# A change to a kernel

A Trainium2 kernel in Tile. Each change is traced through the code before it is run; then its result is given, and at the end why.

## The reference

~~~python
import numpy as np
import jax
import jax.numpy as jnp
def _softmax(x, axis=-1):
    return jax.nn.softmax(x, axis=axis)
def _gelu(x):
    return jax.nn.gelu(x, approximate=True)
def _silu(x):
    return jax.nn.silu(x)
def _sigmoid(x):
    return jax.nn.sigmoid(x)
def _layernorm(x, axis=-1, eps=1e-05):
    m = jnp.mean(x, axis=axis, keepdims=True)
    v = jnp.var(x, axis=axis, keepdims=True)
    return (x - m) / jnp.sqrt(v + eps)
def _scatter_add(tgt, idx, src, axis=0):
    return tgt.at[idx].add(src)
def _segment_sum(src, seg, n):
    return jax.ops.segment_sum(src, seg, n)
kernel_name = 'mk_prb_d1_jaxref_r4_58ec1c'
def setup_inputs(seed: int=0):
    np.random.seed(seed)
    _w = jnp.asarray
    def _L0_attn_setup():
        import jax, jax.numpy as jnp
        import numpy as np
        NUM_HEADS = 16
        D_MODEL = 256
        HEAD_DIM = D_MODEL // NUM_HEADS
        EPS = 1e-06
        def _feature_map(x):
            return jax.nn.elu(x) + 1.0
        key = jax.random.key(seed)
        ks = jax.random.split(key, 9)
        B, S, D = (4, 2048, D_MODEL)
        scale = 1.0 / np.sqrt(D)
        inputs_q = jax.random.normal(ks[0], (B, S, D), dtype=jnp.float32)
        Wq = jax.random.normal(ks[1], (D, D), dtype=jnp.float32) * scale
        Wk = jax.random.normal(ks[2], (D, D), dtype=jnp.float32) * scale
        Wv = jax.random.normal(ks[3], (D, D), dtype=jnp.float32) * scale
        Wo = jax.random.normal(ks[4], (D, D), dtype=jnp.float32) * scale
        bq = jnp.zeros((D,), jnp.float32)
        bk = jnp.zeros((D,), jnp.float32)
        bv = jnp.zeros((D,), jnp.float32)
        bo = jnp.zeros((D,), jnp.float32)
        return {'inputs_q': inputs_q, 'Wq': Wq, 'bq': bq, 'Wk': Wk, 'bk': bk, 'Wv': Wv, 'bv': bv, 'Wo': Wo, 'bo': bo}
    _L0_attn_in = _L0_attn_setup()
    def _L0_ffn_setup():
        import jax, jax.numpy as jnp
        import numpy as np
        MODEL_DIM = 256
        HIDDEN = 512
        NUM_GROUPS = 2
        EXPERTS_PER_GP = 4
        NUM_EXPERTS = NUM_GROUPS * EXPERTS_PER_GP
        TOP_K = 2
        B, T = (2, 512)
        def _swiglu(x):
            a, b = jnp.split(x, 2, axis=-1)
            return jax.nn.silu(a) * b
        key = jax.random.key(seed)
        ks = jax.random.split(key, 7)
        s = 0.02
        return {'x': jax.random.normal(ks[0], (B, T, MODEL_DIM), jnp.float32), 'w_in': jax.random.normal(ks[1], (HIDDEN * 2, MODEL_DIM), jnp.float32) * s, 'w_out': jax.random.normal(ks[2], (MODEL_DIM, HIDDEN), jnp.float32) * s, 'w1': jax.random.normal(ks[3], (HIDDEN * 2, MODEL_DIM), jnp.float32) * s, 'w2': jax.random.normal(ks[4], (NUM_EXPERTS, MODEL_DIM, HIDDEN), jnp.float32) * s, 'wg': jax.random.normal(ks[5], (NUM_GROUPS, MODEL_DIM), jnp.float32) * s, 'we': jax.random.normal(ks[6], (NUM_EXPERTS, MODEL_DIM), jnp.float32) * s, 'gb': jnp.zeros((NUM_GROUPS,), jnp.float32), 'eb': jnp.zeros((NUM_EXPERTS,), jnp.float32)}
    _L0_ffn_in = _L0_ffn_setup()
    _d = {'L0_attn_inputs_q': _L0_attn_in['inputs_q'], 'L0_attn_Wq': _L0_attn_in['Wq'], 'L0_attn_bq': _L0_attn_in['bq'], 'L0_attn_Wk': _L0_attn_in['Wk'], 'L0_attn_bk': _L0_attn_in['bk'], 'L0_attn_Wv': _L0_attn_in['Wv'], 'L0_attn_bv': _L0_attn_in['bv'], 'L0_attn_Wo': _L0_attn_in['Wo'], 'L0_attn_bo': _L0_attn_in['bo'], 'L0_ffn_w_in': _L0_ffn_in['w_in'], 'L0_ffn_w_out': _L0_ffn_in['w_out'], 'L0_ffn_w1': _L0_ffn_in['w1'], 'L0_ffn_w2': _L0_ffn_in['w2'], 'L0_ffn_wg': _L0_ffn_in['wg'], 'L0_ffn_we': _L0_ffn_in['we'], 'L0_ffn_gb': _L0_ffn_in['gb'], 'L0_ffn_eb': _L0_ffn_in['eb']}
    _x0 = _d['L0_attn_inputs_q']
    _d['L0_attn_inputs_q'] = jax.random.normal(jax.random.fold_in(jax.random.key(seed), 1), (16, 512, 256), dtype=_x0.dtype)
    del _x0
    return _d
def reference(L0_attn_inputs_q, L0_attn_Wq, L0_attn_bq, L0_attn_Wk, L0_attn_bk, L0_attn_Wv, L0_attn_bv, L0_attn_Wo, L0_attn_bo, L0_ffn_w_in, L0_ffn_w_out, L0_ffn_w1, L0_ffn_w2, L0_ffn_wg, L0_ffn_we, L0_ffn_gb, L0_ffn_eb):
    def _L0_attn_ref(inputs_q, Wq, bq, Wk, bk, Wv, bv, Wo, bo):
        import jax, jax.numpy as jnp
        import numpy as np
        NUM_HEADS = 16
        D_MODEL = 256
        HEAD_DIM = D_MODEL // NUM_HEADS
        EPS = 1e-06
        def _feature_map(x):
            return jax.nn.elu(x) + 1.0
        B, S, D = inputs_q.shape
        H, Dh = (NUM_HEADS, HEAD_DIM)
        q = (inputs_q @ Wq + bq).reshape(B, S, H, Dh)
        k = (inputs_q @ Wk + bk).reshape(B, S, H, Dh)
        v = (inputs_q @ Wv + bv).reshape(B, S, H, Dh)
        q = _feature_map(q)
        k = _feature_map(k)
        kv = jnp.einsum('bkhd,bkhm->bhdm', k, v)
        out = jnp.einsum('bqhd,bhdm->bqhm', q, kv)
        normalizer = jnp.einsum('bqhd,bkhd->bqh', q, k)
        normalizer = jnp.maximum(normalizer, EPS)
        out = out / normalizer[..., None]
        out = out.reshape(B, S, D)
        return out @ Wo + bo
    def _L0_ffn_ref(x, w_in, w_out, w1, w2, wg, we, gb, eb):
        import jax, jax.numpy as jnp
        import numpy as np
        MODEL_DIM = 256
        HIDDEN = 512
        NUM_GROUPS = 2
        EXPERTS_PER_GP = 4
        NUM_EXPERTS = NUM_GROUPS * EXPERTS_PER_GP
        TOP_K = 2
        B, T = (2, 512)
        def _swiglu(x):
            a, b = jnp.split(x, 2, axis=-1)
            return jax.nn.silu(a) * b
        Bs, Ts, C = x.shape
        S = Bs * Ts
        flat = x.reshape(S, C)
        shared = _swiglu(flat @ w_in.T) @ w_out.T
        g_probs = jax.nn.softmax(flat @ wg.T + gb, axis=-1)
        g_idx = jnp.argmax(g_probs, axis=-1)
        e_logits = flat @ we.T + eb
        egid = jnp.arange(NUM_EXPERTS) // EXPERTS_PER_GP
        masked = jnp.where(g_idx[:, None] == egid[None, :], e_logits, -jnp.inf)
        e_probs = jax.nn.softmax(masked, axis=-1)
        g_prob = jnp.take_along_axis(g_probs, g_idx[:, None], axis=1)
        p_expert = e_probs * g_prob
        topv, topi = jax.lax.top_k(p_expert, TOP_K)
        w_se = jnp.zeros((S, NUM_EXPERTS), x.dtype).at[jnp.arange(S)[:, None], topi].add(topv)
        h = _swiglu(flat @ w1.T)
        routed = jnp.zeros_like(shared)
        for e in range(NUM_EXPERTS):
            routed = routed + h * w_se[:, e:e + 1] @ w2[e].T
        return (shared + routed).reshape(Bs, Ts, C)
    x = L0_attn_inputs_q
    xn = _layernorm(x, axis=-1)
    x = x + _L0_attn_ref(xn, L0_attn_Wq, L0_attn_bq, L0_attn_Wk, L0_attn_bk, L0_attn_Wv, L0_attn_bv, L0_attn_Wo, L0_attn_bo) + _L0_ffn_ref(xn, L0_ffn_w_in, L0_ffn_w_out, L0_ffn_w1, L0_ffn_w2, L0_ffn_wg, L0_ffn_we, L0_ffn_gb, L0_ffn_eb)
    return x
_drawn_inputs = setup_inputs
def setup_inputs(seed=0):
    import zlib
    import numpy as np
    out = dict(_drawn_inputs(seed))
    spreads = {'L0_attn_bq': (0.0, 2.0),
     'L0_attn_bk': (0.0, 2.0),
     'L0_attn_bv': (0.0, 0.8),
     'L0_attn_bo': (0.0, 0.8),
     'L0_ffn_gb': (0.0, 0.8),
     'L0_ffn_eb': (0.0, 0.8)}
    factors = {'L0_attn_Wq': 55.32,
     'L0_attn_Wk': 28.52,
     'L0_ffn_w1': 8.0,
     'L0_ffn_w2': 8.0,
     'L0_ffn_wg': 8.0,
     'L0_ffn_we': 8.0,
     'L0_attn_Wv': 8.0,
     'L0_attn_Wo': 5.575,
     'L0_ffn_w_in': 8.0,
     'L0_ffn_w_out': 8.0}
    for name, (base, spread) in spreads.items():
        noise = np.random.default_rng([zlib.crc32(name.encode()), seed]).standard_normal(out[name].shape)
        drawn = base * np.exp(spread * noise) if base else spread * noise
        out[name] = jnp.asarray(drawn.astype(out[name].dtype))
    for name, factor in factors.items():
        out[name] = (out[name] * factor).astype(out[name].dtype)
    return out
~~~

## The kernel

This version passes the check below.

~~~python
from contextlib import ExitStack
import concourse.bass as bass
import concourse.tile as tile
from concourse import mybir
from concourse._compat import with_exitstack
from concourse.bass import ts
from concourse.masks import make_identity
FP = mybir.dt.float32
AF = mybir.ActivationFunctionType
ALU = mybir.AluOpType
AX = mybir.AxisListType
P = 128
LN_EPS = 1e-5
ATT_EPS = 1e-6
@with_exitstack
def block_kernel(
    ctx: ExitStack,
    tc: tile.TileContext,
    x: bass.AP,
    wq: bass.AP,
    wk: bass.AP,
    wv: bass.AP,
    wo: bass.AP,
    bq: bass.AP,
    bk: bass.AP,
    bv: bass.AP,
    bo: bass.AP,
    w_in: bass.AP,
    w1: bass.AP,
    w_out: bass.AP,
    w2: bass.AP,
    wg: bass.AP,
    we: bass.AP,
    gb: bass.AP,
    eb: bass.AP,
    out: bass.AP,
):
    nc = tc.nc
    B, S, D = x.shape
    G = wg.shape[1]
    E = we.shape[1]
    EG = E // G
    HID = w_out.shape[0]
    DH = 16
    KD = D // P
    KH = HID // P
    NT = S // P
    assert G == 2 and EG == 4 and D == 256 and S == 512
    PAIRS = [(g * EG + i, g * EG + i + d) for g in range(G) for d in range(1, EG) for i in range(EG - d)]
    NP = len(PAIRS)
    GP = NP // G
    TT = B * NT
    TILES = TT + NP - 1
    LINE = [0, 1, 2, 3, 0, 2, 1, 3]
    SPOT = [0, 1, 2, 4, 6, 3]
    NL = len(LINE)
    BASE = D + 2
    ROW = HID + BASE
    TG = 8
    TR = 5
    assert TT % TG == 0
    const = ctx.enter_context(tc.tile_pool(name="const", bufs=1))
    wp = ctx.enter_context(tc.tile_pool(name="weights", bufs=1))
    xp = ctx.enter_context(tc.tile_pool(name="x", bufs=2))
    keep = ctx.enter_context(tc.tile_pool(name="keep", bufs=1))
    work = ctx.enter_context(tc.tile_pool(name="work", bufs=2))
    one = ctx.enter_context(tc.tile_pool(name="one", bufs=1))
    small = ctx.enter_context(tc.tile_pool(name="small", bufs=2))
    dram = ctx.enter_context(tc.tile_pool(name="dram", bufs=1, space=bass.MemoryType.DRAM))
    ps_mm = ctx.enter_context(tc.tile_pool(name="ps_mm", bufs=5, space=bass.MemoryType.PSUM))
    ps_y = ctx.enter_context(tc.tile_pool(name="ps_y", bufs=2, space=bass.MemoryType.PSUM))
    ps_o = ctx.enter_context(tc.tile_pool(name="ps_o", bufs=1, space=bass.MemoryType.PSUM))
    h_d = dram.tile([TT * P, ROW], FP, name="h_d")
    out_rows = out.rearrange("b s d -> (b s) d")
    def load_x(b, pieces=1):
        xt = xp.tile([P, NT, D], FP, tag="x", name=f"x_{b}")
        n = NT // pieces
        for i in range(pieces):
            nc.sync.dma_start(
                out=xt[:, ts(i, n), :], in_=x[b, ts(i, n * P), :].rearrange("(t p) d -> p t d", p=P)
            )
        return xt
    eps_sb = const.tile([P, 1], FP)
    nc.gpsimd.memset(eps_sb, LN_EPS)
    ident = const.tile([P, P], FP)
    make_identity(nc, ident)
    xs = {0: load_x(0, NT)}
    KR = D + E + G
    wkr_sb = wp.tile([P, KD, KR], FP)
    nc.sync.dma_start(out=wkr_sb[:, :, 0:D], in_=wk.rearrange("(c p) f -> p c f", p=P))
    nc.gpsimd.dma_start(out=wkr_sb[:, :, D : D + E], in_=we.rearrange("(c p) e -> p c e", p=P))
    nc.gpsimd.dma_start(out=wkr_sb[:, :, D + E : KR], in_=wg.rearrange("(c p) e -> p c e", p=P))
    wq_sb = wp.tile([P, KD, D], FP)
    nc.sync.dma_start(out=wq_sb, in_=wq.rearrange("(c p) f -> p c f", p=P))
    bkr_sb = const.tile([P, KR], FP)
    nc.gpsimd.dma_start(out=bkr_sb[:, 0:D], in_=bk.partition_broadcast(P))
    nc.gpsimd.dma_start(out=bkr_sb[:, D : D + E], in_=eb.partition_broadcast(P))
    nc.gpsimd.dma_start(out=bkr_sb[:, D + E : KR], in_=gb.partition_broadcast(P))
    bq_sb = const.tile([P, D], FP)
    nc.gpsimd.dma_start(out=bq_sb, in_=bq.partition_broadcast(P))
    bv_sb = const.tile([P, KD], FP)
    nc.gpsimd.dma_start(out=bv_sb, in_=bv.rearrange("(c p) -> p c", p=P))
    bo_sb = const.tile([P, D], FP)
    nc.gpsimd.dma_start(out=bo_sb, in_=bo.partition_broadcast(P))
    if B > 1:
        xs[1] = load_x(1)
    w1_sb = wp.tile([P, KD, 2 * HID], FP)
    nc.sync.dma_start(out=w1_sb, in_=w1.rearrange("(c p) f -> p c f", p=P))
    win_sb = wp.tile([P, KD, 2 * HID], FP)
    nc.sync.dma_start(out=win_sb, in_=w_in.rearrange("(c p) f -> p c f", p=P))
    wv_sb = wp.tile([P, KD, D], FP)
    nc.sync.dma_start(out=wv_sb, in_=wv.rearrange("(c p) f -> p c f", p=P))
    wo_sb = wp.tile([P, KD, D], FP)
    nc.sync.dma_start(out=wo_sb, in_=wo.rearrange("(c p) d -> p c d", p=P))
    wout_sb = wp.tile([P, KH, D], FP)
    nc.sync.dma_start(out=wout_sb, in_=w_out.rearrange("(c p) d -> p c d", p=P))
    w2_sb = wp.tile([P, KH, G * NL * D], FP)
    def load_expert(i):
        return nc.sync.dma_start(
            out=w2_sb[:, :, ts(i, D)],
            in_=w2[:, i // NL * EG + LINE[i % NL], :].rearrange("(c p) d -> p c d", p=P),
        )
    ones = const.tile([P, P], FP)
    nc.gpsimd.memset(ones, 1.0)
    headmask = const.tile([P, P], FP)
    nc.gpsimd.affine_select(
        out=headmask, in_=ones, pattern=[[-DH, P // DH], [0, DH]],
        compare_op=ALU.is_ge, fill=0.0, base=0, channel_multiplier=1,
    )
    nc.gpsimd.affine_select(
        out=headmask, in_=headmask, pattern=[[DH, P // DH], [0, DH]],
        compare_op=ALU.is_ge, fill=0.0, base=DH - 1, channel_multiplier=-1,
    )
    before = const.tile([P, P], FP)
    nc.gpsimd.affine_select(
        out=before, in_=ones, pattern=[[1, P]],
        compare_op=ALU.is_gt, fill=0.0, base=0, channel_multiplier=-1,
    )
    place = const.tile([P, NT * G, EG], FP)
    for j in range(EG):
        nc.gpsimd.memset(place[:, :, j : j + 1], float(j))
    BF = mybir.dt.bfloat16
    count = const.tile([P, P], BF)
    nc.gpsimd.iota(count, pattern=[[1, P]], base=0, channel_multiplier=0,
                   allow_small_or_imprecise_dtypes=True)
    number = const.tile([P, TT], BF)
    nc.gpsimd.iota(number, pattern=[[1, TT]], base=1, channel_multiplier=0,
                   allow_small_or_imprecise_dtypes=True)
    row = const.tile([P, 1], FP)
    nc.gpsimd.iota(row, pattern=[[0, 1]], base=0, channel_multiplier=1,
                   allow_small_or_imprecise_dtypes=True)
    first_slot = const.tile([P, TR], FP)
    nc.gpsimd.iota(first_slot, pattern=[[P, TR]], base=0, channel_multiplier=TR * P,
                   allow_small_or_imprecise_dtypes=True)
    steps = const.tile([P, NP], FP)
    spots = [(g * NL + i) * D for g in range(G) for i in SPOT]
    for c in range(NP):
        nc.gpsimd.memset(steps[:, c : c + 1], float(spots[c] - (spots[c - 1] if c else 0)))
    hot = keep.tile([P, TT, NP], BF)
    ahead_of = keep.tile([P, TT + 1, NP], BF)
    nc.gpsimd.memset(ahead_of[:, 0, :], 0.0)
    def normalize(b):
        xt = xs.pop(b)
        st = small.tile([P, NT, 6], FP, tag="st", name=f"st_{b}")
        mv = small.tile([P, NT, 2], FP, tag="mv", name=f"mv_{b}")
        for t in range(NT):
            nc.vector.bn_stats(out=st[:, t, :], in_=xt[:, t, :])
        for t in range(NT):
            nc.vector.bn_aggr(out=mv[:, t, :], in_=st[:, t, :])
        sd = small.tile([P, NT], FP, tag="sd", name=f"sd_{b}")
        nc.scalar.activation(sd, mv[:, :, 1], AF.Sqrt, bias=eps_sb)
        rs = small.tile([P, NT], FP, tag="rs", name=f"rs_{b}")
        nc.vector.reciprocal(rs, sd)
        xn = work.tile([P, NT, D], FP, tag="xn", name=f"xn_{b}")
        for t in range(NT):
            nc.vector.tensor_scalar(
                xn[:, t, :], xt[:, t, :], mv[:, t, 0:1], rs[:, t : t + 1], ALU.subtract, ALU.mult
            )
        res = work.tile([P, NT, BASE], FP, tag="res", name=f"res_{b}")
        nc.gpsimd.tensor_tensor(
            res[:, :, 0:D], xt, bo_sb.unsqueeze(1).to_broadcast([P, NT, D]), ALU.add
        )
        xnT = work.tile([P, KD, S], FP, tag="xnT", name=f"xnT_{b}")
        for c in range(KD):
            pt = ps_mm.tile([P, S], FP, tag="mm", name=f"pt_{b}_{c}")
            for t in range(NT):
                nc.tensor.transpose(pt[:, ts(t, P)], xn[:, t, ts(c, P)], ident)
            nc.scalar.copy(xnT[:, c, :], pt)
        return res, xn, xnT
    def feature_map(b, y, tag):
        low = one.tile([P, NT, D], FP, tag="low", name=f"{tag}_{b}")
        nc.vector.tensor_scalar(low, y, 0.0, None, ALU.min)
        nc.scalar.activation(low, low, AF.Exp)
        nc.vector.scalar_tensor_tensor(y, y, 0.0, low, ALU.max, ALU.add)
    def project(b, xnT):
        kk = work.tile([P, NT, D], FP, tag="kk", name=f"kk_{b}")
        qq = work.tile([P, NT, D], FP, tag="qq", name=f"qq_{b}")
        lg = small.tile([P, NT, E + G], FP, tag="lg", name=f"lg_{b}")
        for t in range(NT):
            pk = ps_mm.tile([P, KR], FP, tag="mm", name=f"pk_{b}_{t}")
            for k in range(KD):
                nc.tensor.matmul(
                    pk, lhsT=xnT[:, k, ts(t, P)], rhs=wkr_sb[:, k, :],
                    start=(k == 0), stop=(k == KD - 1),
                )
            nc.vector.tensor_tensor(kk[:, t, :], pk[:, 0:D], bkr_sb[:, 0:D], ALU.add)
            nc.vector.tensor_tensor(lg[:, t, :], pk[:, D:KR], bkr_sb[:, D:KR], ALU.add)
        feature_map(b, kk, "km")
        for t2 in range(0, NT, 2):
            pq = ps_mm.tile([P, 2, D], FP, tag="mm", name=f"pq_{b}_{t2}")
            for t in (0, 1):
                for k in range(KD):
                    nc.tensor.matmul(
                        pq[:, t, :], lhsT=xnT[:, k, ts(t2 + t, P)], rhs=wq_sb[:, k, :],
                        start=(k == 0), stop=(k == KD - 1),
                    )
            nc.vector.tensor_tensor(
                qq[:, t2 : t2 + 2, :], pq, bq_sb.unsqueeze(1).to_broadcast([P, 2, D]), ALU.add
            )
        feature_map(b, qq, "qm")
        return qq, kk, lg
    def route(b, lg, res):
        def tl(n, tag):
            return small.tile([P, NT, n], FP, tag=tag, name=f"{tag}_{b}")
        def grouped(a):
            return a.rearrange("p t (g e) -> p t g e", g=G)
        def spread(a):
            return a.unsqueeze(3).to_broadcast([P, NT, G, EG])
        mx = tl(G + 1, "mx")
        nc.vector.tensor_reduce(mx[:, :, 0:G], grouped(lg[:, :, 0:E]), AX.X, ALU.max)
        nc.vector.tensor_reduce(mx[:, :, G : G + 1], lg[:, :, E : E + G], AX.X, ALU.max)
        ex = tl(E + G, "ex")
        nc.vector.tensor_tensor(
            grouped(ex[:, :, 0:E]), grouped(lg[:, :, 0:E]), spread(mx[:, :, 0:G]), ALU.subtract
        )
        nc.vector.tensor_tensor(
            ex[:, :, E : E + G], lg[:, :, E : E + G],
            mx[:, :, G : G + 1].to_broadcast([P, NT, G]), ALU.subtract,
        )
        nc.scalar.activation(ex, ex, AF.Exp)
        sm = tl(G + 1, "sm")
        nc.vector.tensor_reduce(sm[:, :, 0:G], grouped(ex[:, :, 0:E]), AX.X, ALU.add)
        nc.vector.tensor_reduce(sm[:, :, G : G + 1], ex[:, :, E : E + G], AX.X, ALU.add)
        nc.vector.reciprocal(sm, sm)
        gm = tl(G, "gm")
        e0, e1 = ex[:, :, E : E + 1], ex[:, :, E + 1 : E + 2]
        nc.vector.tensor_tensor(gm[:, :, 0:1], e0, e1, ALU.is_ge)
        nc.vector.tensor_tensor(gm[:, :, 1:2], e0, e1, ALU.is_lt)
        pe = tl(E, "pe")
        nc.vector.tensor_tensor(
            grouped(pe), grouped(ex[:, :, 0:E]), spread(sm[:, :, 0:G]), ALU.mult
        )
        pf = pe.rearrange("p t (g e) -> p (t g) e", g=G)
        wins = small.tile([P, NT * G, EG], FP, tag="wins", name=f"wins_{b}")
        beats = small.tile([P, NT * G, EG - 1], FP, tag="beats", name=f"beats_{b}")
        nc.gpsimd.tensor_copy(wins, place)
        for s in range(1, EG):
            n = EG - s
            nc.vector.tensor_tensor(beats[:, :, 0:n], pf[:, :, 0:n], pf[:, :, s:EG], ALU.is_ge)
            nc.vector.tensor_tensor(wins[:, :, 0:n], wins[:, :, 0:n], beats[:, :, 0:n], ALU.add)
            nc.vector.tensor_tensor(
                wins[:, :, s:EG], wins[:, :, s:EG], beats[:, :, 0:n], ALU.subtract
            )
        sel = small.tile([P, NT * G, EG], FP, tag="sel", name=f"sel_{b}")
        nc.vector.scalar_tensor_tensor(
            sel, wins, EG - 2.5, gm.rearrange("p t g -> p (t g)").unsqueeze(2).to_broadcast([P, NT * G, EG]),
            ALU.is_ge, ALU.mult,
        )
        nc.vector.tensor_tensor(
            pe, pe, sm[:, :, G : G + 1].to_broadcast([P, NT, E]), ALU.mult
        )
        mine = hot[:, ts(b, NT), :]
        marks = mine.rearrange("p t (g c) -> p (t g) c", g=G)
        parts = small.tile([P, 2, NT * G, GP], FP, tag="parts", name=f"parts_{b}")
        c = 0
        for d in range(1, EG):
            n = EG - d
            nc.vector.tensor_tensor(
                marks[:, :, c : c + n], sel[:, :, 0:n], sel[:, :, d:EG], ALU.mult
            )
            i, j = (0, 1) if d < EG - 1 else (1, 0)
            nc.vector.tensor_tensor(
                parts[:, i, :, c : c + n], marks[:, :, c : c + n], pf[:, :, 0:n], ALU.mult
            )
            nc.vector.tensor_tensor(
                parts[:, j, :, c : c + n], marks[:, :, c : c + n], pf[:, :, d:EG], ALU.mult
            )
            c += n
        for i in range(2):
            nc.vector.tensor_reduce(
                res[:, :, D + i : D + i + 1],
                parts[:, i].rearrange("p (t g) c -> p t (g c)", g=G), AX.X, ALU.add,
            )
        for t in range(b * NT, (b + 1) * NT):
            nc.gpsimd.tensor_tensor(ahead_of[:, t + 1, :], ahead_of[:, t, :], hot[:, t, :], ALU.add)
    def hidden_rows(b, xnT):
        for t in range(NT):
            halves = []
            for half in range(2):
                ph = ps_mm.tile([P, HID], FP, tag="mm", name=f"phr_{b}_{t}_{half}")
                for k in range(KD):
                    nc.tensor.matmul(
                        ph, lhsT=xnT[:, k, ts(t, P)], rhs=w1_sb[:, k, ts(half, HID)],
                        start=(k == 0), stop=(k == KD - 1),
                    )
                halves.append(ph)
            sa = work.tile([P, HID], FP, tag="sa", name=f"sa_hr_{b}_{t}")
            nc.scalar.activation(sa, halves[0], AF.Silu)
            hr = work.tile([P, HID], FP, tag="hr", name=f"hr_{b}_{t}", bufs=3)
            nc.vector.tensor_tensor(hr, halves[1], sa, ALU.mult)
            nc.sync.dma_start(out=h_d[ts(b * NT + t, P), 0:HID], in_=hr)
    def hidden(b, xnT):
        h = one.tile([P, KH, S], FP, tag="hs", name=f"hs_{b}")
        for f in range(KH):
            halves = []
            for half in range(2):
                ph = ps_mm.tile([P, S], FP, tag="mm", name=f"phs_{b}_{f}_{half}")
                for k in range(KD):
                    nc.tensor.matmul(
                        ph, lhsT=win_sb[:, k, ts(half * KH + f, P)], rhs=xnT[:, k, :],
                        start=(k == 0), stop=(k == KD - 1),
                    )
                halves.append(ph)
            sa = work.tile([P, S], FP, tag="sa", name=f"sa_hs_{b}_{f}")
            nc.scalar.activation(sa, halves[0], AF.Silu)
            nc.vector.tensor_tensor(h[:, f, :], halves[1], sa, ALU.mult)
        return h
    def summarize(b, xn, kk):
        k2 = one.tile([P, 2, D], FP, tag="k2", name=f"k2_{b}")
        nc.gpsimd.tensor_tensor(k2, kk[:, 0:2, :], kk[:, 2:4, :], ALU.add)
        nc.gpsimd.tensor_tensor(k2[:, 0, :], k2[:, 0, :], k2[:, 1, :], ALU.add)
        pxk = ps_mm.tile([P, KD, D], FP, tag="mm", name=f"pxk_{b}")
        for c in range(KD):
            for t in range(NT):
                nc.tensor.matmul(
                    pxk[:, c, :], lhsT=xn[:, t, ts(c, P)], rhs=kk[:, t, :],
                    start=(t == 0), stop=(t == NT - 1),
                )
        xk = one.tile([P, KD, D], FP, tag="xk", name=f"xk_{b}")
        nc.scalar.copy(xk, pxk)
        pks = ps_mm.tile([P, D], FP, tag="mm", name=f"pks_{b}")
        nc.tensor.matmul(pks, lhsT=ones, rhs=k2[:, 0, :], start=True, stop=True)
        ksb = one.tile([P, D], FP, tag="ksb", name=f"ksb_{b}")
        nc.vector.tensor_copy(ksb, pks)
        return xk, ksb
    def mix(b, xk, ksb):
        pvk = ps_mm.tile([P, KD, P], FP, tag="mm", name=f"pvk_{b}")
        for c in range(KD):
            for k in range(KD):
                nc.tensor.matmul(
                    pvk[:, c, :], lhsT=wv_sb[:, k, ts(c, P)], rhs=xk[:, k, ts(c, P)],
                    start=(k == 0), stop=(k == KD - 1),
                )
        vk = one.tile([P, KD, P], FP, tag="vk", name=f"vk_{b}")
        for c in range(KD):
            nc.vector.scalar_tensor_tensor(
                vk[:, c, :], ksb[:, ts(c, P)], bv_sb[:, c : c + 1], pvk[:, c, :], ALU.mult, ALU.add
            )
        nc.vector.tensor_tensor(
            vk, vk, headmask.unsqueeze(1).to_broadcast([P, KD, P]), ALU.mult
        )
        pm = ps_mm.tile([P, KD, D], FP, tag="mm", name=f"pm_{b}")
        for c in range(KD):
            nc.tensor.matmul(
                pm[:, c, :], lhsT=vk[:, c, :], rhs=wo_sb[:, c, :], start=True, stop=True
            )
        kvo = one.tile([P, KD, D], FP, tag="kvo", name=f"kvo_{b}")
        nc.scalar.copy(kvo, pm)
        return kvo
    def attend(b, qq, ksb):
        H = D // DH
        qk = one.tile([P, NT, D], FP, tag="low", name=f"qk_{b}")
        nc.vector.tensor_tensor(qk, qq, ksb.unsqueeze(1).to_broadcast([P, NT, D]), ALU.mult)
        rz = small.tile([P, NT * H], FP, tag="rz", name=f"rz_{b}")
        nc.vector.tensor_reduce(
            rz, qk.rearrange("p t (h e) -> p (t h) e", e=DH), AX.X, ALU.add
        )
        nc.vector.tensor_scalar(rz, rz, ATT_EPS, None, ALU.max)
        nc.vector.reciprocal(rz, rz)
        nc.vector.tensor_tensor(
            qq.rearrange("p t (h e) -> p (t h) e", e=DH),
            qq.rearrange("p t (h e) -> p (t h) e", e=DH),
            rz.unsqueeze(2).to_broadcast([P, NT * H, DH]), ALU.mult,
        )
        qT = one.tile([P, KD, S], FP, tag="qT", name=f"qT_{b}")
        for c in range(KD):
            pt = ps_mm.tile([P, S], FP, tag="mm", name=f"pqt_{b}_{c}")
            for t in range(NT):
                nc.tensor.transpose(pt[:, ts(t, P)], qq[:, t, ts(c, P)], ident)
            nc.scalar.copy(qT[:, c, :], pt)
        return qT
    def gather(b, res, qT, kvo, hs):
        for t in range(NT):
            po = ps_o.tile([P, D], FP, tag="po", name=f"po_{b}_{t}")
            parts = [(hs[:, f, ts(t, P)], wout_sb[:, f, :]) for f in range(KH)]
            parts += [(qT[:, c, ts(t, P)], kvo[:, c, :]) for c in range(KD)]
            for i, (a, w) in enumerate(parts):
                nc.tensor.matmul(po, lhsT=a, rhs=w, start=(i == 0), stop=(i == len(parts) - 1))
            nc.vector.tensor_tensor(res[:, t, 0:D], po, res[:, t, 0:D], ALU.add)
        nc.sync.dma_start(
            out=h_d[ts(b, S), HID:ROW].rearrange("(t p) h -> p t h", p=P), in_=res
        )
    def order():
        I32, U32 = mybir.dt.int32, mybir.dt.uint32
        total = keep.tile([P, NP], FP)
        nc.vector.tensor_copy(total, ahead_of[:, TT, :])
        pc = ps_mm.tile([P, 2 * NP], FP, tag="mm", name="pc")
        nc.tensor.matmul(pc[:, 0:NP], lhsT=before, rhs=total, start=True, stop=True)
        nc.tensor.matmul(pc[:, NP:], lhsT=ones, rhs=total, start=True, stop=True)
        pcs = keep.tile([P, 2 * NP], FP)
        nc.vector.tensor_copy(pcs, pc)
        ci = keep.tile([P, NP], I32)
        nc.vector.tensor_scalar(ci, pcs[:, NP:], float(P - 1), None, ALU.add)
        nc.vector.tensor_scalar(ci, ci, 7, 7, ALU.arith_shift_right, ALU.logical_shift_left)
        PAD = 8
        runs = [keep.tile([P, PAD + NP], FP, name=f"runs_{i}") for i in range(2)]
        for r in runs:
            nc.gpsimd.memset(r, 0.0)
        nc.vector.tensor_copy(runs[0][:, PAD:], ci)
        for i, d in enumerate((1, 2, 4, 8)):
            a, r = runs[i % 2], runs[(i + 1) % 2]
            nc.vector.tensor_tensor(r[:, PAD:], a[:, PAD:], a[:, PAD - d : PAD - d + NP], ALU.add)
        starts = runs[0][:, PAD - 1 : PAD - 1 + NP]
        off = keep.tile([P, NP], FP)
        nc.vector.tensor_tensor(off, pcs[:, 0:NP], starts, ALU.add)
        sl = one.tile([P, TT, NP], FP, tag="low", name="sl")
        nc.vector.tensor_tensor(
            sl, ahead_of[:, 0:TT, :], off.unsqueeze(1).to_broadcast([P, TT, NP]), ALU.add
        )
        nc.vector.tensor_tensor(sl, sl, hot, ALU.mult)
        slot = keep.tile([P, TT], I32)
        slf = keep.tile([P, TT], FP)
        nc.vector.tensor_reduce(slf, sl, AX.X, ALU.add)
        nc.vector.tensor_copy(slot, slf)
        part = keep.tile([P, 2, TT], I32)
        nc.vector.tensor_scalar(part[:, 0, :], slot, P - 1, None, ALU.bitwise_and)
        nc.vector.tensor_scalar(part[:, 1, :], slot, 7, None, ALU.arith_shift_right)
        place_of = keep.tile([P, 2, TT], BF)
        nc.vector.tensor_copy(place_of, part)
        at = keep.tile([P, TR, NP], FP)
        nc.vector.tensor_tensor(
            at, starts.unsqueeze(1).to_broadcast([P, TR, NP]),
            first_slot.unsqueeze(2).to_broadcast([P, TR, NP]), ALU.is_le,
        )
        nc.vector.tensor_tensor(
            at, steps.unsqueeze(1).to_broadcast([P, TR, NP]), at, ALU.mult
        )
        of = keep.tile([P, TR], FP)
        nc.vector.tensor_reduce(of, at, AX.X, ALU.add)
        where = keep.tile([P, TR], I32)
        nc.vector.tensor_copy(where, of)
        pi = ps_y.tile([P, 2 * TILES], FP, tag="py", name="pi")
        for g in range(TT // TG):
            row_of, tile_of = (place_of[:, i, ts(g, TG)].unsqueeze(2) for i in range(2))
            lo = work.tile([P, TG, P], BF, tag="lo", name=f"lo_{g}")
            nc.vector.tensor_tensor(
                lo, count.unsqueeze(1).to_broadcast([P, TG, P]), row_of.to_broadcast([P, TG, P]),
                ALU.is_equal,
            )
            at_tile = one.tile([P, TG, TILES], BF, tag="at_tile", name=f"at_tile_{g}")
            nc.vector.tensor_tensor(
                at_tile, count[:, 0:TILES].unsqueeze(1).to_broadcast([P, TG, TILES]),
                tile_of.to_broadcast([P, TG, TILES]), ALU.is_equal,
            )
            hi = work.tile([P, TG, 2, TILES], BF, tag="hi", name=f"hi_{g}")
            nc.vector.tensor_tensor(
                hi[:, :, 0, :], at_tile,
                number[:, ts(g, TG)].unsqueeze(2).to_broadcast([P, TG, TILES]), ALU.mult,
            )
            nc.vector.tensor_scalar(hi[:, :, 1, :], at_tile, row, None, ALU.mult)
            for t in range(TG):
                nc.tensor.matmul(
                    pi, lhsT=lo[:, t, :], rhs=hi[:, t].rearrange("p i n -> p (i n)"),
                    start=(g + t == 0), stop=(g * TG + t == TT - 1),
                )
        pis = keep.tile([P, 2, TILES], FP)
        nc.vector.tensor_copy(pis.rearrange("p i n -> p (i n)"), pi)
        free = keep.tile([P, TILES], FP)
        nc.vector.tensor_scalar(free, pis[:, 0, :], 0.0, float(2 * TT * P), ALU.is_equal, ALU.mult)
        tok = keep.tile([P, TILES], FP)
        nc.vector.scalar_tensor_tensor(
            tok, pis[:, 0, :], float(P), pis[:, 1, :], ALU.mult, ALU.add
        )
        source = keep.tile([P, TILES], U32)
        nc.vector.tensor_scalar(source, tok, float(-P), 0.0, ALU.add, ALU.max)
        goal = keep.tile([P, TILES], U32)
        nc.vector.scalar_tensor_tensor(goal, tok, float(-P), free, ALU.add, ALU.add)
        return source, goal, where
    regs = []
    def experts(i, source, goal, where):
        hg = work.tile([P, ROW], FP, tag=("kk", "qq", "xn")[i % 3], name=f"hg_{i}")
        nc.gpsimd.indirect_dma_start(
            out=hg, out_offset=None, in_=h_d,
            in_offset=bass.IndirectOffsetOnAxis(ap=source[:, i : i + 1], axis=0),
        )
        pt = ps_mm.tile([P, KH, P], FP, tag="mm", name=f"pht_{i}")
        for f in range(KH):
            nc.tensor.transpose(pt[:, f, :], hg[:, ts(f, P)], ident)
        hT = work.tile([P, KH, P], FP, tag="hr", name=f"hT_{i}", bufs=3)
        nc.scalar.copy(hT, pt)
        py = ps_y.tile([P, 2, D], FP, tag="py", name=f"py_{i}")
        if i % TR == 0:
            _, regs[:] = nc.values_load_multi_w_load_instructions(
                where[i // TR : i // TR + 1, :], engines=[mybir.EngineType.PE],
                min_val=0, max_val=(G * NL - 2) * D,
                skip_runtime_bounds_check_because="a sum of steps up to one of the pairs, whatever the counts",
            )
        for f in range(KH):
            nc.tensor.matmul(
                py.rearrange("p j d -> p (j d)"), lhsT=hT[:, f, :],
                rhs=w2_sb[:, f, bass.ds(regs[i % TR], 2 * D)],
                start=(f == 0), stop=(f == KH - 1),
            )
        y = work.tile([P, D], FP, tag="y", name=f"y_{i}", bufs=4)
        nc.vector.scalar_tensor_tensor(
            y, py[:, 0, :], hg[:, ROW - 2 : ROW - 1], hg[:, HID : HID + D], ALU.mult, ALU.add
        )
        nc.vector.scalar_tensor_tensor(
            y, py[:, 1, :], hg[:, ROW - 1 : ROW], y, ALU.mult, ALU.add
        )
        nc.gpsimd.indirect_dma_start(
            out=out_rows, out_offset=bass.IndirectOffsetOnAxis(ap=goal[:, i : i + 1], axis=0),
            in_=y, in_offset=None, bounds_check=TT * P - 1, oob_is_err=False,
        )
    def front(b, res, xn, xnT):
        qq, kk, lg = project(b, xnT)
        route(b, lg, res)
        return qq, kk
    waiting = list(range(G * NL))
    here = normalize(0)
    ready = front(0, *here)
    for b in range(B):
        (res, xn, xnT), (qq, kk) = here, ready
        if b + 2 < B:
            xs[b + 2] = load_x(b + 2)
        if b + 1 < B:
            here = normalize(b + 1)
            ready = front(b + 1, *here)
        else:
            lists = order()
        hidden_rows(b, xnT)
        xk, ksb = summarize(b, xn, kk)
        hs = hidden(b, xnT)
        kvo = mix(b, xk, ksb)
        qT = attend(b, qq, ksb)
        gather(b, res, qT, kvo, hs)
        for e in waiting[: 2 if b + 1 < B else G * NL]:
            tc.keep_in_program_order(load_expert(e))
        waiting = waiting[2:]
    for i in range(TILES):
        experts(i, *lists)
def kernel(**inputs):
    import numpy as np
    import concourse.bacc as bacc
    from concourse.bass_utils import run_bass_kernel_spmd
    attn = {k[len("L0_attn_"):]: np.asarray(v) for k, v in inputs.items() if k.startswith("L0_attn_")}
    ffn = {k[len("L0_ffn_"):]: np.asarray(v) for k, v in inputs.items() if k.startswith("L0_ffn_")}
    x = attn["inputs_q"]
    given = {
        "x": x,
        "wq": attn["Wq"], "wk": attn["Wk"], "wv": attn["Wv"], "wo": attn["Wo"],
        "bq": attn["bq"], "bk": attn["bk"], "bv": attn["bv"], "bo": attn["bo"],
        "w_in": ffn["w_in"].T, "w1": ffn["w1"].T, "w_out": ffn["w_out"].T,
        "w2": ffn["w2"].transpose(2, 0, 1),
        "wg": ffn["wg"].T, "we": ffn["we"].T, "gb": ffn["gb"], "eb": ffn["eb"],
    }
    nc = bacc.Bacc("TRN2", target_bir_lowering=False, num_devices=1)
    arrays, aps = {}, {}
    for name, a in given.items():
        a = np.ascontiguousarray(a)
        arrays[f"in_{name}"] = a
        aps[name] = nc.dram_tensor(
            f"in_{name}", a.shape, mybir.dt.from_np(a.dtype), kind="ExternalInput"
        ).ap()
    aps["out"] = nc.dram_tensor("out_0", x.shape, mybir.dt.from_np(x.dtype), kind="ExternalOutput").ap()
    with tile.TileContext(nc) as tc:
        block_kernel(tc, **aps)
    r = run_bass_kernel_spmd(nc, [arrays], core_ids=[0])
    return r.results[0]["out_0"]
~~~

## The check

Each version is built for the chip and then run in the instruction-level simulator with its race detector on. The run must end, and the outputs must be finite and agree with the reference within bounds. A version can fail by a data race, a semaphore race, a deadlock, NaN or inf, wrong values, a read of memory that it has not written, or a refusal by the build. The simulator fills memory that was never written with NaN and refuses most reads of bytes that still belong to an earlier tile. Tile gives a tile its slot at its first write; tiles of one tag take their slots in the order in which the code first writes them, while other ready work may be reordered; a deadlock over slots is found when the kernel is built. The race detector takes semaphore waits and drains, with what follows from them, as order. Queue order serves between TensorE's matmuls and transposes, except in the row-tile case below; on another engine it does not order a compute instruction's write after an earlier compute instruction's read, whatever the distance. It also counts as data races, when nothing orders them, two engines on one PSUM bank and 32-partition quadrant, reads included; two matmuls from different row tiles of one tiling mode into one bank and quadrant; and two Pool instructions in which different Q7 cores both read or both write the same 16 partitions, the cores being counted from each operand's start partition. A wait on an engine's compute instruction covers its earlier compute instructions. Most reads of SBUF or PSUM bytes last written under another tensor's name are refused, padding included.

## Change 1, to the kernel above

~~~diff
--- before.py
+++ after.py
@@ -1,3 +1,4 @@
+import itertools
 from contextlib import ExitStack
 import concourse.bass as bass
 import concourse.tile as tile
@@ -56,6 +57,7 @@
     NL = len(LINE)
     BASE = D + 2
     ROW = HID + BASE
+    AHEAD = 2
     TG = 8
     TR = 5
     assert TT % TG == 0
@@ -397,9 +399,7 @@
             for i, (a, w) in enumerate(parts):
                 nc.tensor.matmul(po, lhsT=a, rhs=w, start=(i == 0), stop=(i == len(parts) - 1))
             nc.vector.tensor_tensor(res[:, t, 0:D], po, res[:, t, 0:D], ALU.add)
-        nc.sync.dma_start(
-            out=h_d[ts(b, S), HID:ROW].rearrange("(t p) h -> p t h", p=P), in_=res
-        )
+            nc.sync.dma_start(out=h_d[ts(b * NT + t, P), HID:ROW], in_=res[:, t, :])
     def order():
         I32, U32 = mybir.dt.int32, mybir.dt.uint32
         total = keep.tile([P, NP], FP)
@@ -487,15 +487,19 @@
         nc.vector.scalar_tensor_tensor(goal, tok, float(-P), free, ALU.add, ALU.add)
         return source, goal, where
     regs = []
-    def experts(i, source, goal, where):
-        hg = work.tile([P, ROW], FP, tag=("kk", "qq", "xn")[i % 3], name=f"hg_{i}")
+    buffers = itertools.cycle(("kk", "qq", "xn"))
+    def fetch(i, source, name):
+        hg = work.tile([P, ROW], FP, tag=next(buffers), name=f"{name}_{i}")
         nc.gpsimd.indirect_dma_start(
             out=hg, out_offset=None, in_=h_d,
             in_offset=bass.IndirectOffsetOnAxis(ap=source[:, i : i + 1], axis=0),
         )
+        return hg
+    def experts(i, source, goal, where, ahead=None):
+        hg = fetch(i, source, "hg")
         pt = ps_mm.tile([P, KH, P], FP, tag="mm", name=f"pht_{i}")
         for f in range(KH):
-            nc.tensor.transpose(pt[:, f, :], hg[:, ts(f, P)], ident)
+            nc.tensor.transpose(pt[:, f, :], (hg if ahead is None else ahead)[:, ts(f, P)], ident)
         hT = work.tile([P, KH, P], FP, tag="hr", name=f"hT_{i}", bufs=3)
         nc.scalar.copy(hT, pt)
         py = ps_y.tile([P, 2, D], FP, tag="py", name=f"py_{i}")
@@ -543,12 +547,14 @@
         hs = hidden(b, xnT)
         kvo = mix(b, xk, ksb)
         qT = attend(b, qq, ksb)
+        if b + 1 == B:
+            ahead = [fetch(i, lists[0], "ha") for i in range(AHEAD)]
         gather(b, res, qT, kvo, hs)
         for e in waiting[: 2 if b + 1 < B else G * NL]:
             tc.keep_in_program_order(load_expert(e))
         waiting = waiting[2:]
     for i in range(TILES):
-        experts(i, *lists)
+        experts(i, *lists, ahead[i] if i < AHEAD else None)
 def kernel(**inputs):
     import numpy as np
     import concourse.bacc as bacc
~~~

### Trace

1. The diff, hunk by hunk.
 - `import itertools`: host-side only.
 - `AHEAD = 2`: a count.
 - `gather`: one store of `res` per batch becomes four stores, `h_d[ts(b * NT + t, P), HID:ROW]` from `res[:, t, :]`.
 - `experts`: the row load moves into `fetch`, whose tag comes from a shared cycle "kk", "qq", "xn". The transposes read `ahead` when it is given.
 - Batch loop: at b = 15, two `fetch` calls stand between `attend` and `gather`.
 - Last loop: `ahead[i]` is handed to trips 0 and 1.

2. Sizes. x is (16, 512, 256), so B=16, NT=4, TT=64 and 8192 rows. NP=12, GP=6, TILES=75. HID=512, BASE=258, ROW=770. `h_d` is [8192, 770] fp32. Columns 0:512 come from `hidden_rows`; columns 512:770 come only from `gather`.

3. Do the split stores write the same bytes? For b=0, t=0 the rows are 0:128. For b=7, t=2 they are (28+2)·128 = 3840:3968; the old form gave 7·512 + 2·128 = 3840. For b=15, t=3 they are 8064:8192. The source `res[:, t, :]` is 258 wide, equal to 770−512. Columns 0:256 are finished by the add on the line above, and columns 256 and 257 by `route`'s two `tensor_reduce` calls, which write every t. The stores agree.

4. Can the new tiles deadlock over slots? Each of the three tags has two slots of 4·256·4 = 4096 bytes per partition, and a fetched tile needs 770·4 = 3080.
 - `ha_0` draws "kk" after `kk_14` and `kk_15`, so it takes the slot of `kk_14`, last read by `summarize(14)`.
 - `ha_1` draws "qq" and takes the slot of `qq_14`, last read by `attend(14)`.
 - The cycle continues: `hg_0` "xn" in the slot of `xn_14`; `hg_1` "kk" in that of `kk_15`; `hg_2` "qq" in that of `qq_15`; `hg_3` "xn" in that of `xn_15`; `hg_4` "kk" in that of `ha_0`.
 - `ha_0` is last read by the transposes of trip 0, which need only a PSUM tile and `ident`. A middle trip, `hg_40`, draws "kk" and reuses the slot of `hg_37`, freed two steps of that tag earlier. `hg_74` behaves alike.
 No holder waits on a later tile of its tag, so no cycle forms.

5. Is `lists` defined when `ahead` is built? At b=15 the `else` branch runs `lists = order()` at the top of the trip, before `hidden_rows(15)`. `lists[0]` is `source`, a [128, 75] index tile, fully written by its `tensor_scalar`. That read is sound.

6. Are the hidden columns ready for the early fetch? `hidden_rows(15)` stands above it in program order and stores to `h_d[..., 0:HID]`. `in_=h_d` is the whole tile, so dependency tracking makes the fetch wait for every earlier store, those of batches 0 to 14 in columns 512:770 included.

7. What of columns 512:770 for batch 15? `out=hg` is all [128, 770], so each row is read in full. Rows 7680:8192 get those columns from `nc.sync.dma_start(out=h_d[ts(b * NT + t, P), HID:ROW], in_=res[:, t, :])` in `gather(15)`, which follows the fetch. The tracked write-after-read edge puts the store behind the fetch, so on every schedule the fetch sees these columns unwritten. No other line writes them: `h_d` has one buffer and only these two writers.

8. Do tiles 0 and 1 contain batch-15 rows? A slot is `starts` + the pair's count on lower partitions (`before` matmul) + `ahead_of` on the same partition. So tokens of a pair are ordered by partition first, then by token tile 0 to 63. With an illustrative 680 tokens in pair 0, about 5.3 per partition, tile 0 covers partitions 0 to about 23, drawing from all 64 token tiles. Batch 15 is tiles 60 to 63, one sixteenth, so about 8 of the 128 rows. Were the pair smaller than 128, the whole of it would lie in tile 0. Tile 1 is filled the same way. Two tiles with no batch-15 row would be improbable for this data. Empty slots go to row 0 through `ALU.max` with 0.0, and row 0 is written.

9. Does an `ahead` tile's unwritten part reach a result? The transposes take `ts(f, P)` for f=0..3, columns 0:512. The two `scalar_tensor_tensor` lines read columns 512:768 and 768, 769 from `hg`, refetched in `experts` after `gather(15)` and complete. So the output values would be right: `ha_i` and `hg_i` use the same `source` column and hold the same hidden rows. The unwritten columns are moved by DMA into SBUF and then ignored.

10. Is an ignored copy harmless under the check? The check counts a read of memory that was never written as a failure in itself, and the gather DMA performs that read on 258 columns of several rows. Such memory holds NaN. The fault is met at the DMA, before any consumer.

11. Remaining places. `ahead` is passed for i < 2 and None for 2 to 74. The last 16 stores of expert weights ended at b=7 (two each trip), so the sync queue holds no load that the new stores could block in batch 15. Neighbours of the new fetches on the Pool queue are the `summarize(15)` adds before and the experts' fetches after, with no dependence running backward. `transpose` takes fp32 SBUF from `ha` as from `hg`; the PSUM tags are unaltered.

12. Weighing. Slots, store ranges, output ordering and values close. What stays open is the full-row early gather over batch 15's unwritten columns, an order fixed by the dependency itself. The forecast is a refusal for reading never-written memory at `ha_0`. The chance of passing rests on the simulator letting a DMA carry NaN that nobody consumes.

Verdict before the run: it reads memory that it has not written, or goes out of bounds (chance of passing: 22 in 100).

### Result

The version produced NaN or inf.

~~~text
NonfiniteError: h_d_87 has 2322 nan elements, 2.3559253246753245% of the runs that the gather moves
~~~

## Trying a fix

Steps 7, 8 and 10 found this. The 2322 NaN elements of `h_d` are 9 rows of 258 unwritten columns, 2.356% of 128·770. The early gather needs a source that holds only `hidden_rows` output, so it gets its own DRAM tile, gathered whole.

~~~diff
--- before.py
+++ after.py
@@ -74,4 +74,5 @@
     ps_o = ctx.enter_context(tc.tile_pool(name="ps_o", bufs=1, space=bass.MemoryType.PSUM))
     h_d = dram.tile([TT * P, ROW], FP, name="h_d")
+    hid_d = dram.tile([TT * P, HID], FP, name="hid_d")
     out_rows = out.rearrange("b s d -> (b s) d")
     def load_x(b, pieces=1):
@@ -312,4 +313,5 @@
             nc.vector.tensor_tensor(hr, halves[1], sa, ALU.mult)
             nc.sync.dma_start(out=h_d[ts(b * NT + t, P), 0:HID], in_=hr)
+            nc.sync.dma_start(out=hid_d[ts(b * NT + t, P), :], in_=hr)
     def hidden(b, xnT):
         h = one.tile([P, KH, S], FP, tag="hs", name=f"hs_{b}")
@@ -489,8 +491,8 @@
     regs = []
     buffers = itertools.cycle(("kk", "qq", "xn"))
-    def fetch(i, source, name):
-        hg = work.tile([P, ROW], FP, tag=next(buffers), name=f"{name}_{i}")
+    def fetch(i, source, name, rows=h_d, width=ROW):
+        hg = work.tile([P, width], FP, tag=next(buffers), name=f"{name}_{i}")
         nc.gpsimd.indirect_dma_start(
-            out=hg, out_offset=None, in_=h_d,
+            out=hg, out_offset=None, in_=rows,
             in_offset=bass.IndirectOffsetOnAxis(ap=source[:, i : i + 1], axis=0),
         )
@@ -549,5 +551,5 @@
         qT = attend(b, qq, ksb)
         if b + 1 == B:
-            ahead = [fetch(i, lists[0], "ha") for i in range(AHEAD)]
+            ahead = [fetch(i, lists[0], "ha", hid_d, HID) for i in range(AHEAD)]
         gather(b, res, qT, kvo, hs)
         for e in waiting[: 2 if b + 1 < B else G * NL]:
~~~

All 64 stores into `hid_d` precede the early gathers, so every row they can name is fully written, and the transposes read only those 512 columns. The full `hg` gathers still follow `gather(15)`. SBUF and PSUM totals stay as they were; DRAM grows by 16 MiB, and each `hr` gains a second reader that its slot must wait for. The remaining risk is a fault in the untested order of the new fetches, which the NaN hid. Chance of passing: 88 in 100.

The patched version passed the check.

The run confirms that nothing refuses the early gathers once they read `hid_d`, whose rows are all written by then; the patched version was not run on a chip. The patch cures the fault and keeps both early fetches. It gives up economy: 64 more stores and a second copy of the hidden rows, of which two gathers read a part. Its hunks were tested only together.

## Why change 1 failed

The rule is the check's: memory that was never written holds NaN, and a DMA that moves it fails the version, whether or not any instruction consumes the copy.

In the kernel before the change every fetch stood after `gather(15)`.

By the code a chip would move leftover bytes and ignore them, since the output lines read columns 512:770 from the refetched `hg` (chip not run).

The trace in hindsight. Steps 7 and 8 decided it: the early gather takes rows in full, before batch 15's last 258 columns exist. Step 8's estimate of about 8 rows stands against nine in the message.

Step 4 is false in "reuses the slot of `hg_37`": "kk" has two slots and goes `hg_34`, `hg_37`, `hg_40`, so the slot is that of `hg_34`. Step 11 is false in "stores of expert weights": they are 16 loads, two each trip for b=0 to 7. Step 12's "refusal for reading never-written memory" came instead as NaN found in the moved rows.

The result settles the open doubt of step 12: a NaN that a DMA moves still fails the check, even when no instruction consumes the copy. Step 9's reading that the transposes need columns 0:512 alone is what the patched version builds on. No step claimed a second fault, and the patched version showed none.

To carry over. When a gather of full rows is hoisted above later writers of the same DRAM rows, check every column it moves, not only those its consumer reads: under this check unwritten columns fail even when nothing uses them.
